# A change to a kernel

A Trainium2 kernel in raw Bass. Each change is traced through the code before it is run; then its result is given, and at the end why.

## The inputs

The reference program's inputs, by name, type and shape:

~~~text
L0_attn_x: float32 [2, 1024, 256]
L0_attn_W_qkv: float32 [768, 256]
L0_attn_b_qkv: float32 [768]
L0_attn_W_out: float32 [256, 256]
L0_attn_b_out: float32 [256]
L0_ffn_gate_w: float32 [16, 256]
L0_ffn_expert_up_w: float32 [16, 352, 256]
L0_ffn_expert_down_w: float32 [16, 256, 176]
L0_ffn_shared_up_w: float32 [704, 256]
L0_ffn_shared_down_w: float32 [256, 352]
L0_c: float32 [2, 256]
L0_wmod: float32 [256, 1536]
~~~

## The kernel

This version passes the check below. Parts that the changes do not touch are left out, as marked.

~~~python
from contextlib import ExitStack
import concourse.bass as bass
from concourse import mybir
F32 = mybir.dt.float32
F32R = mybir.dt.float32r
BF16 = mybir.dt.bfloat16
F16 = mybir.dt.float16
I32 = mybir.dt.int32
U32 = mybir.dt.uint32
ALU = mybir.AluOpType
ACT = mybir.ActivationFunctionType
AX = mybir.AxisListType
P = 128
B, S, H = 2, 1024, 256
NH, HD = 16, 16
T = B * S
KH = H // P
NT = T // P
CH = 512
NC = T // CH
TPC = CH // P
HG = 4
# ... lines 23 to 28 left out
TWO_ONES = 1.0 + 0x3F80 / 2.0 ** 23
# ... lines 30 to 32 left out
SI = 2 * EI
# ... lines 34 to 41 left out
SUP = 2 * SI
# ... lines 43 to 57 left out
SLOTS = 3
# ... lines 59 to 61 left out
PART_RUNS = ((0, 3, 0, 0), (3, 2, 0, 1), (5, 1, 0, 2))
NPR = sum(n for _, n, _, _ in PART_RUNS) * HD
NAUG = NPR + 3
# ... lines 65 to 153 left out
EARLY_RAW = {1: (11, 12), 2: (13,), 3: (14,), 4: (15, 16), 5: (17,)}
# ... lines 155 to 203 left out
    use, count = {}, {"t": 0, 0: 0, 1: 0, 2: 0}
    def book(piece, bank):
        use[piece] = (bank, count[bank])
# ... lines 207 to 257 left out
def program(nc, x, wqk, bqk, wv, bv, wout, bout, cT, wmod, wgate, wsh, wexp, qkd, modrows, hTd, xd, padd, zd, wd, out):
    with ExitStack() as ctx:
        def sem(name):
            return ctx.enter_context(nc.semaphore(name))
# ... lines 262 to 277 left out
        cE = keep.put("cE", [P, 3, KH, B], F32)
        modT = keep.put("modT", [P, 4, B], F32)
# ... lines 280 to 310 left out
        Qs, Ks, Vst = {}, {}, {}
        for i in (2, 0, 1):
            Qs[i] = att.put(f"Qs{i}", [P, S // CH, HG, CH], BF16)
            Ks[i] = att.put(f"Ks{i}", [P, HG, S], BF16)
# ... lines 315 to 319 left out
        A = AP[:, :, :, :, :].rearrange("p i a m c -> p (i a m c)").bitcast(F32)[:, 0:NIT * CH].rearrange(
            "p (q t n d) -> p q t n d", n=NIT, q=S // CH, t=TPC)
        Hx1 = nc.alloc_sbuf_tensor_at("Hx1", [P, TPC, ROWW], F32, offset=att0 + ATT + NIT * CH * 4)
        assert NIT * CH * 4 + TPC * ROWW * 4 <= 2 * 3 * 4 * CH * 2
        OT = [outs.put(f"OT{i}", [P, CH], F32) for i in range(2)]
# ... lines 325 to 340 left out
        MCOL = NROW * KH * B
        MC = raw[:, KH * 3 * H:KH * 3 * H + MCOL]
        MCg = [raw[:, KH * 3 * H + (1 + i) * MCOL:KH * 3 * H + (1 + i) * MCOL + MCOL // 2].rearrange(
            "p (m b) -> p m b", b=B) for i in range(3)]
# ... lines 345 to 364 left out
        Wog = under.put("Wog", [P, B, KH, H], F32)
        hv = under.put("hv", [P, KH, CH], F32)
        SBr = under.put("SBr", [P, B, H], F32)
        CBr = under.put("CBr", [P, B, H], F32)
# ... lines 369 to 397 left out
        GBr = late.put("GBr", [P, B, H], F32)
# ... lines 399 to 421 left out
        allb = [ctx.enter_context(nc.psum_tensor(f"bank{i}", [P, CH], F32))[:, :] for i in range(8)]
        mbank, ebank, pvb, tb = allb[0:RING], allb[RING:2 * RING], allb[6], allb[7]
        wbank = {"t": tb, 0: allb[0], 1: allb[1], 2: allb[6]}
        xbank, ubank, abank, ybank = allb[3], allb[4:6], allb[6], allb[7]
        s_up, s_out = (allb[4:6], allb[2:4]), allb[6:8]
# ... lines 427 to 433 left out
        const_done = sem("const_done")
        negc_exp = sem("negc_exp")
        silu_c = sem("silu_c")
# ... lines 437 to 443 left out
        xn_ready = sem("xn_ready")
        xnT_ps = sem("xnT_ps")
        hT_ready = sem("hT_ready")
        hT_low = sem("hT_low")
        wsplit_hi = sem("wsplit_hi")
        wsplit_lo = sem("wsplit_lo")
# ... lines 450 to 452 left out
        parts_done = [sem(f"parts_done{i}") for i in range(B)]
# ... lines 454 to 457 left out
        v_ps = sem("v_ps")
        v_read = sem("v_read")
        staged_v = [sem(f"staged_v{i}") for i in range(SLOTS)]
        staged = [sem(f"staged{i}") for i in range(SLOTS)]
# ... lines 462 to 465 left out
        aug_in = [[sem(f"aug_in{i}_{h}") for h in range(2)] for i in range(SLOTS)]
# ... lines 467 to 532 left out
        x_add = sem("x_add")
        diag_done = sem("diag_done")
        z_scaled = sem("z_scaled")
        z_ps = sem("z_ps")
        z_step = sem("z_step")
# ... lines 538 to 544 stand in the diff
            if n:
                eng.wait_ge(bank_read[bank], n)
        def was_read(eng, piece):
            bank, n = USE[piece]
            eng.wait_ge(bank_read[bank], n + 1)
# ... lines 550 to 574 left out
        def pad_experts(queue, which, lo, hi):
            queue.wait_ge(prow_ready, 1)
            queue.wait_ge(pad_kept, 16 * 4)
            _, first = nc.values_load_multi_w_load_instructions(
                prow[0:1, lo:hi], engines=(which,), min_val=0, max_val=NE * STR - P,
                skip_runtime_bounds_check_because="an expert's stretch has room for every token and the rows behind")
            for e in range(lo, hi):
                queue.dma_start(xd[bass.ds(first[e - lo], P), :], padd[e]).then_inc(pad_out, 16)
        def sums_of(i, first, n):
            if PE_PAIRS[i] == LAST_PAIR:
                return allb[i + first][:, 0:H].unsqueeze(1)
            return allb[i][:, first * H:(first + n) * H].rearrange("p (t h) -> p t h", h=H)
        def gate_of(k):
            return GBr[:, 2 * k // (NT // B), :].unsqueeze(1).broadcast_to([P, 2, H])
        def low_part(eng, ops, c, k):
            eng.wait_ge(hT_ready, 2 * (KH * c + k) + 2)
            ops.tensor_tensor(hl[c % 2][:, k, :], OT[k][:, :], hh[c % 2][:, k, :].bitcast(F32),
                              ALU.subtract).then_inc(hT_low, 1)
        def aug(queue, slot, half):
            for part in range(3):
                queue.dma_start(
                    Qs[slot][NPR + part:NPR + part + 1, half, :, :].rearrange("o j (i q) -> o (j i) q", i=TPC),
                    MT[half][part * HG * TPC:(part + 1) * HG * TPC, :]
                ).then_inc(aug_in[slot][half], 16)
        def wide(ap, n):
            return ap.unsqueeze(3).broadcast_to([P, TPC, ap.shape[2], n])
        def each(ap, n):
            return ap.unsqueeze(2).broadcast_to([P, TPC, n])
        def other(ap, n):
            return ap.unsqueeze(2).broadcast_to([P, TPC, n, ap.shape[2]])
        EARLY_ROWS = 2
        def rows_waits(eng, c, t):
# ... lines 607 to 612 left out
            if c == 1 and t == 0:
                for i in range(2):
                    eng.wait_ge(parts_out[i], 16 * 4 * PART_DMAS * B)
        def attention(body):
            for n in range(-1, NIT):
                body(n, lambda d=0, n=n: ((n + d) % SLOTS, (n + d) // SLOTS), n < 1, n == NIT - 1)
        @block.sync
        def _(sp):
# ... lines 621 to 630 left out
            sp.dma_start(Bv[:, :], bv.rearrange("(a n) -> a n", a=1).broadcast_to([P, H])).then_inc(v_in, 16)
# ... lines 632 to 635 left out
            sp.dma_start(Bo[:, :], bout.rearrange("(a n) -> a n", a=1).broadcast_to([P, H])).then_inc(w_in, 16)
# ... lines 637 to 639 left out
            def write_tile(c, i):
                b, half, m = c // (S // CH), c % (S // CH), M_ORDER[i]
# ... lines 642 to 645 left out
            def stage_half(n, slot, half):
                q, k = (qkd[t, n // NG, n % NG].rearrange("i (d j) s -> (i d) j s", j=HG) for t in range(2))
                cols = slice(half * CH, (half + 1) * CH)
                for first, count, qi, ki in PART_RUNS:
                    sp.dma_start(Qs[slot][first * HD:(first + count) * HD, half, :, :],
                                 q[qi * HD:(qi + count) * HD, :, cols]).then_inc(staged[slot], 16)
                    sp.dma_start(Ks[slot][first * HD:(first + count) * HD, :, cols],
                                 k[ki * HD:(ki + count) * HD, :, cols]).then_inc(staged[slot], 16)
            def stage(n, slot):
                for half in range(S // CH):
# ... lines 656 to 671 left out
            def keep_pads():
                sp.wait_ge(pad_made, PADS_MADE)
                zeros = PADZ[:, :].unsqueeze(1)
                sp.dma_start(padd.rearrange("e p w -> p e w")[:, :, 0:H],
                             zeros.broadcast_to([P, NE, H])).then_inc(pad_kept, 16)
                sp.dma_start(padd.rearrange("e p w -> p e w")[:, :, H:ROWW], PADM[:, 0:NE, :]).then_inc(pad_kept, 16)
                spare = xd[NE * STR:XROWS, :].rearrange("(e p) w -> p e w", p=P)
                sp.dma_start(spare[:, :, 0:H], zeros.broadcast_to([P, SPARE, H])).then_inc(pad_kept, 16)
# ... lines 680 to 697 left out
            def load_words(k):
                if k == 0:
                    sp.wait_ge(staged_v[LAST_SLOT], 16 * (1 + (NIT - 1) // SLOTS))
# ... lines 701 to 706 left out
            def load_raw(k):
                if k in (PRE, PRE + 1):
                    sp.wait_ge(pad_kept, 16 * 4)
                else:
                    sp.wait_ge(w_raw[k - 2], WORDS_OUT)
                sp.dma_start(SA[(k - PRE) % 2][:, :], wexp[k - NSH]).then_inc(w_raw[k], 16)
# ... lines 713 to 717 left out
                sp.dma_start(wd[k - PRE][:, 2 * HIW:EW], h[:, HIW:RAW].bitcast(F32)).then_inc(w_raw[k], 16)
            def load_final(k):
                place_free(k)
                sp.wait_ge(w_raw[k], WORDS_OUT)
# ... lines 722 to 727 stand in the diff
                    stage_half(0, 0, 0)
                    write_tile(0, 2)
                    write_tile(0, 3)
                    write_tile(1, 0)
# ... lines 732 to 738 left out
                    sp.wait_ge(v_read, 2 * (S // CH))
                    sp.wait_ge(const_done, N_CONST)
                    for s in range(SLOTS - 1):
# ... lines 742 to 746 left out
                    sp.dma_start(gate[:, :, :], modrows[:, 3 * H:4 * H].rearrange(
                        "(a b) h -> a b h", a=1).broadcast_to([P, B, H])).then_inc(modrow_out, 16)
# ... lines 749 to 751 left out
                    for i in range(2):
                        sp.wait_ge(parts_out[i], 16 * 4 * PART_DMAS * B)
                    sp.wait_ge(v_read, 2 * NC)
                    sp.dma_start(Wg[:, :, :], wgate).then_inc(wg_in, 16)
                    for i, dst in enumerate((SBr, CBr, GBr)):
                        sp.dma_start(dst[:, :, :], modrows[:, i * H:(i + 1) * H].rearrange(
                            "(a b) h -> a b h", a=1).broadcast_to([P, B, H])).then_inc(modrow_in, 16)
                    return
                slot = at(0)[0]
                sp.wait_ge(bank_read["t"], USE[("max", n, 1)][1] + 1)
# ... lines 762 to 774 stand in the diff
                if n == 0:
                    keep_pads()
                for k in EARLY_STORES.get(n, ()):
                    store_words(k)
# ... lines 779 to 822 left out
            for s in range(-1, SN):
                for piece in POST_SP.get(s, ()):
                    work(piece)
            for b in range(NB):
                load_block(b)
                for piece in BLOCK_SP.get(b, ()):
# ... lines 829 to 849 left out
        def _(pool):
# ... lines 851 to 854 left out
            nc.gpsimd.memset(mask[:, :], 0.0).then_inc(const_done, 1)
            nc.gpsimd.memset(Vall[:, :, :, :, HD:HD + 1], 1.0).then_inc(const_done, 1)
            nc.gpsimd.memset(Vall[:, :, :, :, HD + 1:32], 0.0).then_inc(const_done, 1)
            pool.wait_ge(ident_done, 2)
            nc.gpsimd.tensor_copy(identb[:, :], ident[:, :]).then_inc(const_done, 1)
            pool.wait_ge(const_done, 4)
# ... lines 861 to 882 stand in the diff
                if k < tiles:
                    c, i, m = S // CH + k // 4, k % 4, M_ORDER[k % 4]
                    pool.wait_ge(qk_read, 2 * k + 2)
                    if k >= 2:
# ... lines 887 to 889 left out
                if k:
                    c, m = S // CH + (k - 1) // 4, M_ORDER[(k - 1) % 4]
# ... lines 892 to 894 left out
            def setup():
# ... lines 896 to 898 left out
                for b in range(B):
                    nc.gpsimd.tensor_tensor(gbias[:, b, :], gate[:, b, :], Bo[:, :], ALU.mult).then_inc(xb_ready, 1)
                pool.wait_ge(v_read, 2 * NC)
                pool.wait_ge(parts_done[B - 1], 4 * (S // CH))
                for b in range(B):
                    for k in range(KH):
                        nc.gpsimd.tensor_tensor(Wog[:, b, k, :], Wo[:, k, :], gate[:, b, :], ALU.mult).then_inc(wog_done, 1)
            def add_bias(i):
                if i == 0:
                    pool.wait_ge(xb_ready, B)
                    pool.wait_ge(xn_ready, NT)
                if i % 4 == 0:
                    pool.wait_ge(mp_step, (2 + i // 4) * 9 + 4)
                t, b = X[:, 2 * i:2 * i + 2, :], i // (NT // 2 // B)
                nc.gpsimd.tensor_tensor(t, t, gbias[:, b, :].unsqueeze(1).broadcast_to([P, 2, H]),
# ... lines 914 to 954 left out
            def make_rows(c, t):
                n, b = c * TPC + t, c // (S // CH)
                rows_waits(pool, c, t)
                nc.gpsimd.tensor_scalar(chosen(c)[:, t, 0:H], X[:, n, :], mv2[:, t, 0:1], rstd2[:, t:t + 1],
                                        ALU.subtract, ALU.mult).then_inc(h_step, 1)
                pool.wait_ge(h_step, 2 * n + 1)
                nc.gpsimd.tensor_tensor(chosen(c)[:, t, 0:H], chosen(c)[:, t, 0:H], CBr[:, b, :], ALU.mult).then_inc(h_step, 1)
# ... lines 962 to 989 left out
            def work(piece):
# ... lines 991 to 993 left out
                if what == "bias":
# ... lines 995 to 1005 left out
            def body(n, at, first, last):
                if n == -1:
                    return
                for s in range(NS):
                    if on_diagonal(s):
                        for pair in range(HG // 2):
                            k = masked_before(s) + pair
                            pool.wait_ge(exp_done, n * (EXP * HEADS) + EXP * (HG * s + 2 * pair + 2))
                            nc.gpsimd.tensor_tensor(tick[:, k:k + 1], ident[:, 0:1], ident[:, 0:1], ALU.mult)
# ... lines 1015 to 1017 left out
                    for piece in LATE_POOL.get((n, s), ()):
                        work(piece)
                    for k in PRE_POOL.get((n, s), ()):
                        split_item(k)
            attention(body)
            for s in range(-1, SN):
                for piece in POST_POOL.get(s, ()):
# ... lines 1025 to 1035 left out
        def _(act):
            act.wait_ge(c_in, 16)
            nc.scalar.activation(cE[:, 0], cS[:, :, :], ACT.Exp, scale=-1.0).then_inc(negc_exp, 1)
# ... lines 1039 to 1045 left out
            def hT_evict(c, k):
                b = c // (S // CH)
                n = KH * c + k
                act.wait_ge(xnT_ps, n + 1)
                if n == 0:
# ... lines 1051 to 1058 stand in the diff
                                     scale=modT[:, 2 + k, b:b + 1], bias=modT[:, k, b:b + 1]).then_inc(hT_ready, 1)
            def round_tile(c, i):
                dst, src = PT[c % 2][:, part_at(M_ORDER[i], 1), M_ORDER[i], :], Rq[i % 2][:, :]
                if c < S // CH:
                    act.wait_ge(split_step, 4 * c + i + 1)
                    nc.scalar.activation(dst, src, ACT.Copy).then_inc(qk_high, 1)
                else:
                    act.wait_ge(rest_done, 4 * (c - S // CH) + i + 1)
                    nc.scalar.activation(dst, src, ACT.Copy).then_inc(round_done, 1)
            hT_evict(0, 0)
            hT_evict(0, 1)
# ... lines 1070 to 1072 left out
            for c in range(NC):
                for i, m in enumerate(M_ORDER):
                    n = 4 * c + i
                    bank = allb[QK_RING + n % QK_RING]
                    act.wait_ge(qk_ps, n + 1)
                    if c >= 2:
                        if c > 2:
                            act.wait_ge(parts_done[1], 4 * (c - 3) + i + 1)
                        nc.scalar.activation(Fq[m], bank, ACT.Identity, bias=Bqk[:, m:m + 1]).then_inc(qk_read, 1)
                        act.wait_ge(parts_out[c % 2], 16 * 4 * PART_DMAS)
                        nc.scalar.activation(PT[c % 2][:, part_at(m, 0), m, :], bank, ACT.Identity,
                                             bias=Bqk[:, m:m + 1]).then_inc(qk_read, 1)
# ... lines 1085 to 1099 stand in the diff
                if o >= 2:
                    act.wait_ge(oT_ps, o - 1)
                nc.scalar.activation(OT[qc][:, :], pvb, ACT.Copy).then_inc(ot_ready, 1)
            def copy_out(c, k):
                act.wait_ge(aT_ps, KH * c + k + 1)
# ... lines 1105 to 1111 left out
            def exponential(c):
                was_read(act, ("lg", c))
                nc.scalar.activation(rt["exp"][:, :, :], rt["logit"][:, :, :], ACT.Exp).then_inc(rexp_done, 1)
# ... lines 1115 to 1148 left out
            def body(n, at, first, last):
                if n == -1:
                    round_tile(NC - 1, 3)
                    act.wait_ge(parts_done[B - 1], 4 * (S // CH))
                    return
                for s in range(NS):
                    qc, kt = STEPS[s]
                    w = CH - (max(0, kt - TPC * qc)) * P
                    for j in range(HG):
# ... lines 1158 to 1161 left out
                        nc.scalar.activation(Pr[(2 * s + j // 2) % 4][:, j % 2, 0:w], ebank[p % RING][:, 0:w],
                                             ACT.Exp, scale=SCALE).then_inc(exp_done, EXP)
                        if j == 1:
                            for piece in LATE_ACT.get((n, s), ()):
# ... lines 1166 to 1186 left out
            for s in range(-1, SN):
                if s >= 0 and S_ORDER[s][0] == "u":
                    s_gates(*S_ORDER[s][1:])
                for piece in POST_ACT.get(s, ()):
# ... lines 1191 to 1215 left out
            def make_diagonal(i):
# ... lines 1217 to 1220 left out
                nc.scalar.activation(DG[:, i // TOPK, j, :], ident[:, :], ACT.Identity,
                                     scale=W4[:, t, j:j + 1]).then_inc(diag_done, 1)
            def scale_outputs(t):
                act.wait_ge(z_in[t], z_count(t))
                for j in range(TOPK):
                    ins = nc.scalar.activation(Z[:, t, j, :], Z[:, t, j, :], ACT.Identity, scale=W4[:, t, j:j + 1])
# ... lines 1227 to 1243 left out
        def _(dve):
            def first_statistics(c):
                k = c * LN_STEPS
                tiles = range(c * TPC, (c + 1) * TPC)
                cols = slice(c * TPC, (c + 1) * TPC)
                dve.wait_ge(x_in[c], 16)
                for t in tiles:
                    nc.vector.bn_stats(stats[:, t, :], X[:, t, :]).then_inc(ln_step, 1)
                for i, t in enumerate(tiles):
                    dve.wait_ge(ln_step, k + i + 1)
                    nc.vector.bn_aggr(mv[:, t, :], stats[:, t, :]).then_inc(ln_step, 1)
                dve.wait_ge(ln_step, k + 2 * TPC)
                nc.vector.tensor_scalar(vare[:, cols], mv[:, cols, 1], EPS, None, ALU.add).then_inc(ln_step, 1)
                dve.wait_ge(ln_step, k + 2 * TPC + 1)
                nc.vector.reciprocal(rvar[:, cols], vare[:, cols]).then_inc(ln_step, 1)
            first_statistics(0)
            def normalise_tokens(c, dst):
                for t in range(c * TPC, (c + 1) * TPC):
                    nc.vector.tensor_scalar(dst[:, t - c * TPC, :], X[:, t, :], mv[:, t, 0:1], rstd[:, t:t + 1],
                                            ALU.subtract, ALU.mult).then_inc(xn_ready, 1)
            dve.wait_ge(negc_exp, 1)
            nc.vector.tensor_scalar(cE[:, 1], cE[:, 0], 1.0, None, ALU.add).then_inc(silu_c, 1)
            dve.wait_ge(silu_c, 1)
            nc.vector.reciprocal(cE[:, 2], cE[:, 1]).then_inc(silu_c, 1)
            dve.wait_ge(silu_c, 2)
            nc.vector.tensor_tensor(cS[:, :, :], cS[:, :, :], cE[:, 2], ALU.mult).then_inc(silu_c, 1)
# ... lines 1270 to 1278 left out
            nc.vector.tensor_copy(modT[:, 0:2, :], allb[7][:, 0:4].rearrange("p (m b) -> p m b", b=B)).then_inc(mod_read, 1)
            nc.vector.tensor_scalar(modT[:, 2:4, :], allb[7][:, 4:8].rearrange("p (m b) -> p m b", b=B),
                                    1.0, None, ALU.add).then_inc(mod_read, 1)
            first_statistics(1)
            def normalise_chunk(c):
                if c >= 2:
                    dve.wait_ge(xnT_ps, KH * (c - 1))
                dve.wait_ge(rstd_done, c + 1)
                normalise_tokens(c, xn[c % 2])
            for k in range(KH):
                low_part(dve, nc.vector, 0, k)
            def rest_tile(c, i):
                m, k = M_ORDER[i], 4 * c + i
                dve.wait_ge(qk_high, 8 * c + HIGH_AT[i])
                if k >= 2:
                    dve.wait_ge(parts_done[0], k - 1)
                nc.vector.scalar_tensor_tensor(out=Rq[i % 2][:, :], in0=allb[QK_RING + k % QK_RING], scalar=Bqk[:, m:m + 1],
                                               in1=PT[c % 2][:, part_at(m, 0), m, :], op0=ALU.add,
                                               op1=ALU.subtract).then_inc(split_step, 1)
            def low_tile(c, i):
                m, k = M_ORDER[i], 4 * c + i
                dve.wait_ge(qk_high, 8 * c + ROUND_AT[i])
                nc.vector.tensor_tensor(PT[c % 2][:, part_at(m, 2), m, :], Rq[i % 2][:, :], PT[c % 2][:, part_at(m, 1), m, :],
                                        ALU.subtract).then_inc(parts_done[0], 1)
            def row_columns():
                dve.wait_ge(mod_ps, 2)
                ps = allb[2][:, 0:MCOL].rearrange("p (m b) -> p m b", b=B)
                dst = MC.rearrange("p (b m) -> p m b", b=B)
                one, two, four = KH, 2 * KH, 4 * KH
                nc.vector.tensor_copy(dst[:, 0:one], ps[:, 0:one]).then_inc(modrow_step, 1)
                nc.vector.tensor_scalar(dst[:, one:two], ps[:, one:two], 1.0, None, ALU.add).then_inc(modrow_step, 1)
                nc.vector.tensor_scalar(MCg[0], ps[:, two:four], 0.0, 2.0, ALU.is_ge, ALU.mult).then_inc(modrow_step, 1)
                nc.vector.tensor_scalar(MCg[1], ps[:, two:four], -1.0, 0.25, ALU.mult, ALU.max).then_inc(modrow_step, 1)
                dve.wait_ge(modrow_step, 4)
                nc.vector.tensor_tensor(MCg[2], ps[:, two:four], MCg[1], ALU.max).then_inc(modrow_step, 1)
                dve.wait_ge(modrow_step, 5)
                nc.vector.scalar_tensor_tensor(out=dst[:, two:four], in0=MCg[0], scalar=-1.0, in1=MCg[2],
                                               op0=ALU.add, op1=ALU.mult).then_inc(modrow_step, 1)
            def turned_rows():
                dve.wait_ge(mod_ps, 3)
                nc.vector.tensor_copy(MCT, allb[2][0:MCOL, 0:P]).then_inc(modrow_step, 1)
            def add_value_bias(c, v):
                dve.wait_ge(v_ps, 2 * c + v + 1)
                if c == 0 and v == 0:
                    dve.wait_ge(v_in, 32)
                b, kt = c // (S // CH), (c % (S // CH)) * TPC + 2 * v
                for u in range(2):
                    ins = nc.vector.tensor_tensor(
                        Vall[:, b * NG:(b + 1) * NG, kt + u, :, 0:HD],
# ... lines 1328 to 1350 stand in the diff
                if half:
                    dve.wait_ge(m_red, n * UNITS + UNITS)
                    nc.vector.tensor_tensor(src, src, mxB[:, :, :], ALU.max).then_inc(mp_step, 1)
                    dve.wait_ge(mp_step, k + 1)
# ... lines 1355 to 1360 left out
                nc.vector.tensor_scalar(MP[:, 0], v, -1.0, None, ALU.mult).then_inc(mp_step, 1)
                dve.wait_ge(mp_step, k + 1)
                nc.vector.scalar_tensor_tensor(out=mr[:, :, :], in0=v, scalar=-1.0, in1=MP[:, 0],
                                               op0=ALU.mult, op1=ALU.subtract).then_inc(mp_step, 1)
# ... lines 1365 to 1373 left out
            def normalise(o):
# ... lines 1375 to 1377 left out
                if o == 0:
                    for c in range(2):
                        dve.wait_ge(parts_out[c], 16 * 4 * PART_DMAS * B)
# ... lines 1381 to 1383 left out
                nc.vector.tensor_tensor(dst, ps[:, :, :, 0:HD], R[:, :, :].unsqueeze(3).broadcast_to([P, TPC, HG, HD]),
                                        ALU.mult).then_inc(bank_read["t"], 1)
# ... lines 1386 to 1403 left out
            def make_rows(c, t):
                n, b = c * TPC + t, c // (S // CH)
                rows_waits(dve, c, t)
                nc.vector.scalar_tensor_tensor(out=chosen(c)[:, t, 0:H], in0=X[:, n, :], scalar=mv2[:, t, 0:1],
                                               in1=CBr[:, b, :], op0=ALU.subtract, op1=ALU.mult).then_inc(h_step, 1)
                dve.wait_ge(h_step, 2 * TPC * EARLY_ROWS + n - TPC * EARLY_ROWS + 1)
                nc.vector.scalar_tensor_tensor(out=chosen(c)[:, t, 0:H], in0=chosen(c)[:, t, 0:H], scalar=rstd2[:, t:t + 1],
                                               in1=SBr[:, b, :], op0=ALU.mult, op1=ALU.add).then_inc(h_rows, 1)
# ... lines 1412 to 1414 left out
            def soften(c):
# ... lines 1416 to 1423 left out
                nc.vector.tensor_tensor(rt["logit"][:, :, :], logits, rt["max"][:, :].unsqueeze(2).broadcast_to([P, TPC, NE]),
                                        ALU.subtract).then_inc(read_of(("lg", c)), 1)
            def route(c, lo, hi):
# ... lines 1427 to 1443 left out
                step(tt, r["logit"], r["exp"], each(r["rec"], NE), ALU.mult)
# ... lines 1445 to 1448 left out
                step(tt, r["geq"], r["geq"], lowg[:, :, :].unsqueeze(1).broadcast_to([P, TPC, NGR, NGR]), ALU.mult)
# ... lines 1450 to 1453 left out
                step(tt, r["kept"].rearrange(by_group, g=NGR), score.rearrange(by_group, g=NGR),
                     wide(r["gsel"], EPG), ALU.mult)
# ... lines 1456 to 1462 left out
                step(tt, hot[:, :, :, :], iota16[:, :].unsqueeze(1).unsqueeze(1).broadcast_to([P, TPC, TOPK, NE]),
                     EF.unsqueeze(3).broadcast_to([P, TPC, TOPK, NE]), ALU.is_equal)
# ... lines 1465 to 1467 left out
                if lo <= did[0] < hi:
# ... lines 1469 to 1471 left out
                    nc.vector.tensor_tensor(pv, hot[:, :, :, :], other(prior, TOPK), ALU.mult).then_inc(
# ... lines 1473 to 1476 left out
                step(stt, out=pos[:, cols, :], in0=EF, scalar=float(STR), in1=RK[:, :, :], op0=ALU.mult, op1=ALU.add)
# ... lines 1478 to 1481 left out
                step(tt, W4[:, cols, :], r["val"][:, :, 0:TOPK], each(r["wrec"], TOPK), ALU.mult)
                assert did[0] == ROUTE_STEPS
            def totals():
# ... lines 1485 to 1490 left out
                ts(nb1[:, :], counts, 1.0 / P, (P - 1.0) / (2 * P), ALU.mult, ALU.add).then_inc(read_of(("cnt",)), 1)
# ... lines 1492 to 1497 left out
                tt(pv, nblk[:, :].unsqueeze(1).broadcast_to([P, NE, NE]), lowincl[:, :, :], ALU.mult).then_inc(tot_step, 1)
                ts(gap[:, :], nblk[:, :], -1.0, float(SLOT_ROWS), ALU.mult, ALU.add).then_inc(tot_step, 1)
# ... lines 1500 to 1504 left out
                tt(cgap[:, :], cmp[:, :], gap[:, :], ALU.mult).then_inc(tot_step, 1)
# ... lines 1506 to 1511 left out
                ts(dg[:, 0, :], ident[:, 0:NB + 1], eclip[:, 0:1], None, ALU.mult).then_inc(tot_step, 1)
                after(12)
                ts(dg[:, 1, :], ident[:, 0:NB + 1], rcol[:, 0:1], None, ALU.mult).then_inc(tot_step, 1)
            def count_sends():
# ... lines 1516 to 1518 left out
                ts(zcount, zcount, -1.0 / YRING, (YRING - 1.0) / (2 * YRING), ALU.mult, ALU.add).then_inc(tot_step, 1)
# ... lines 1520 to 1522 left out
                ts(zwait, zcount, -MAGIC, 16.0, ALU.add, ALU.mult).then_inc(tot_step, 1)
            def block_tables():
# ... lines 1525 to 1530 left out
                for i, (first, d) in enumerate(PLACE_STEPS):
                    if i > 1:
                        dve.wait_ge(tab_ready, 2 * i + 1)
                    nc.vector.tensor_scalar(by if i else moved, experts, float(first), d, ALU.is_ge, ALU.mult).then_inc(tab_ready, 1)
# ... lines 1535 to 1566 left out
                    block_tables()
                if what == "lo":
                    low_words(dve, nc.vector, piece[1])
                if what == "xl":
                    rows_low(piece[1])
# ... lines 1572 to 1578 stand in the diff
                        add_value_bias(2, v)
                    max_parts(0, 0)
                    last_v = UNITS - TPC * PER_V3
                    for u in range(DIAG_UNITS, last_v):
                        row_maximum(0, u)
                        if u == DIAG_UNITS + 2 * KH * PER_QK3 - 1:
                            max_copy(0, 0, None)
                    for v in range(2):
                        for u in range(last_v + 2 * PER_V3 * v, last_v + 2 * PER_V3 * (v + 1)):
                            row_maximum(0, u)
                        add_value_bias(NC - 1, v)
                    return
                max_parts(n, 1)
                if last:
                    max_copy(n, 1, at(-1))
                    for s in range(NS):
# ... lines 1595 to 1598 left out
                        for piece in LATE_DVE.get((n, s), ()):
                            work(piece)
                    return
                for what, i in ORDER:
                    if what == "unit":
                        row_maximum(n + 1, i)
                        for piece in UNIT_DVE.get((n, i), ()):
# ... lines 1606 to 1617 left out
            def s_multiply(c, f):
# ... lines 1619 to 1622 left out
                nc.vector.tensor_tensor(s_act[i % 2][0:n, :], s_up[i % 2][1][0:n, :], s_gate[i % 2][0:n, :],
                                        ALU.mult).then_inc(s_mult, 1)
# ... lines 1625 to 1629 left out
            def s_add(c, i):
# ... lines 1631 to 1636 left out
                nc.vector.tensor_tensor(y, s_out[i].rearrange("p (t h) -> p t h", t=2), GBr[:, c // (S // CH), :].unsqueeze(1)
                                        .broadcast_to([P, 2, H]), ALU.mult).then_inc(s_gated, 1)
# ... lines 1639 to 1646 left out
            def find_outputs(b):
                g, tmp = G[b % GRING], ytmp[b % 2]
                nc.vector.scalar_tensor_tensor(out=tmp[:, :], in0=g[:, H:H + TOPK], scalar=EBR[:, b:b + 1],
                                               in1=g[:, H + TOPK:ROWW], op0=ALU.is_equal, op1=ALU.mult).then_inc(yix_step, 1)
# ... lines 1651 to 1653 left out
            for s in range(-1, SN):
                if s >= 0 and S_ORDER[s][0] == "u":
                    s_multiply(*S_ORDER[s][1:])
                for piece in POST_DVE.get(s, ()):
# ... lines 1658 to 1662 left out
                for d in LATE_SUMS.get(s, ()):
                    s_add(*S_ORDER[d][1:])
                for piece in POST_DVE.get(s + 0.5, ()):
# ... lines 1666 to 1668 left out
            def multiply_unit(u):
# ... lines 1670 to 1675 left out
                nc.vector.tensor_tensor(a[:, 0:EI], up[:, EI:2 * EI], sg[u % 2][:, :], ALU.mult)
                nc.vector.tensor_tensor(a[:, P + 64:P + 64 + TAIL], up[:, EI + P:2 * EI], sg[u % 2][:, P:EI],
                                        ALU.mult).then_inc(a_done, 1)
# ... lines 1679 to 1684 left out
            def add_pair(i, k):
# ... lines 1686 to 1691 left out
                nc.vector.tensor_tensor(z[:, :, 0, :], z[:, :, 0, :], gate_of(k), ALU.mult).then_inc(z_step, 1)
                dve.wait_ge(z_step, ADD_STEPS * i + 3)
                nc.vector.tensor_tensor(X[:, two, :], X[:, two, :], z[:, :, 0, :], ALU.add).then_inc(z_step, 1)
            def finish(i, first, n):
                k = PE_PAIRS[i]
                t = slice(2 * k + first, 2 * k + first + n)
                dve.wait_ge(z_ps, 2 * i + first + n)
                nc.vector.tensor_tensor(Z[:, t, 0, :], sums_of(i, first, n), gate_of(k)[:, 0:n, :], ALU.mult).then_inc(s_gated, 1)
                dve.wait_ge(s_gated, 2 * NC + i + first + 1)
                nc.vector.tensor_tensor(X[:, t, :], X[:, t, :], Z[:, t, 0, :], ALU.add).then_inc(fin_done, 1)
            for s in range(-1, NB + 2):
# ... lines 1703 to 1708 left out
                for piece in BLOCK_DVE.get(s, ()):
# ... lines 1710 to 1717 left out
            for first in range(2):
                finish(PE_PAIRS.index(LAST_PAIR), first, 1)
        @block.tensor
        def _(pe):
            def modulation(ms, bank):
                for n, m in enumerate(ms):
                    for k in range(KH):
                        ins = nc.tensor.matmul(bank[:, n * B:(n + 1) * B], Wm[:, k, m * P:(m + 1) * P],
                                               cS[:, k, :], start=(k == 0), stop=(k == KH - 1))
                ins.then_inc(mod_ps, 1)
            def turn_columns():
                pe.wait_ge(modrow_step, 6)
                nc.tensor.transpose(allb[2][0:MCOL, 0:P], MC, ident[:, :]).then_inc(mod_ps, 1)
# ... lines 1731 to 1736 left out
            def unread_products(n):
                for _ in range(n):
                    nc.tensor.matmul(allb[QK_RING], Wqkh[:, 0, 0:P], Wqkh[:, 0, :], start=True, stop=True)
            def turn(c):
                for k in range(KH):
                    n = KH * c + k
                    pe.wait_ge(xn_ready, TPC * (c + 1))
                    if n >= KH:
                        pe.wait_ge(hT_ready, 2 * (n - KH + 1))
                    for t in range(TPC):
                        ins = nc.tensor.transpose(allb[k][:, t * P:(t + 1) * P], xn[c % 2][:, t, k * P:(k + 1) * P], ident[:, :])
                    ins.then_inc(xnT_ps, 1)
            def score_unit(n, slot, u):
# ... lines 1750 to 1756 left out
                nc.tensor.matmul(mbank[u % RING][:, 0:w], Qs[slot][0:NPR, i // TPC, j, (i % TPC) * P:(i % TPC + 1) * P],
                                 Ks[slot][0:NPR, j, k0:k0 + w], start=not diag, stop=True,
                                 skip_group_check=True).then_inc(m_ps, 1)
            pe.wait_ge(mod_in, 16)
            pe.wait_ge(silu_c, 3)
            modulation(range(4), allb[7])
# ... lines 1763 to 1766 left out
            for c in range(NC):
                pe.wait_ge(hT_low, KH * (c + 1))
                if c == 0:
                    pe.wait_ge(wsplit_lo, 1)
                if c == NC - 1:
                    pe.wait_ge(staged[0], 16 * STAGE_DMAS)
                for i, m in enumerate(M_ORDER):
                    n = 4 * c + i
                    if n >= QK_RING:
                        if n - QK_RING < 4 * (S // CH):
                            pe.wait_ge(split_step, n - QK_RING + 1)
                        else:
                            pe.wait_ge(qk_read, 2 * (n - QK_RING - 4 * (S // CH) + 1))
                    for k in range(KH):
                        for a, (w, h) in enumerate(((Wqkh, hh), (Wqkh, hl), (Wqkl, hh))):
                            ins = nc.tensor.matmul(allb[QK_RING + n % QK_RING], w[:, k, m * P:(m + 1) * P],
                                                   h[c % 2][:, k, :], start=(k == 0 and a == 0),
                                                   stop=(k == KH - 1 and a == 2))
                        if k == KH - 1:
                            ins.then_inc(qk_ps, 1)
                        if c == NC - 1:
                            for u in range(PER_QK3):
# ... lines 1789 to 1794 stand in the diff
                        turn_max()
                if c == 0:
                    pe.wait_ge(wsplit_lo, 2)
                    pe.wait_ge(mod_read, 2)
                for v in range(2):
                    if c:
                        pe.wait_ge(v_read, 2 * (c - 1) + v + 1)
                    if c == NC - 1 and v == 1:
                        pe.wait_ge(bank_read["t"], USE[("max", 0, 0)][1] + 1)
                    for u in range(2):
                        t0 = (2 * v + u) * P
                        for k in range(KH):
                            for a, (h, w) in enumerate(((hh, Wvh), (hl, Wvh), (hh, Wvl))):
                                ins = nc.tensor.matmul(allb[6 + v][:, u * H:(u + 1) * H], h[c % 2][:, k, t0:t0 + P],
# ... lines 1809 to 1812 left out
                        if c == 2:
                            if v == 0 and u == 0:
                                pe.wait_ge(hT_ready, 2 * KH * NC)
                                pe.wait_ge(modrow_step, 7)
                                pe.wait_ge(const_done, N_CONST)
                                pe.wait_ge(staged[0], 16 * STAGE_DMAS // 2)
                            for w in range(PER_V2):
                                score_unit(0, 0, PER_V2 * (2 * v + u) + w)
# ... lines 1821 to 1831 stand in the diff
                for t in range(TPC):
                    ins = nc.tensor.transpose(tb[:, t * P:(t + 1) * P], OT[o % 2][:, t * P:(t + 1) * P], ident[:, :])
                ins.then_inc(oT_ps, 1)
            def products(n, slot, s):
# ... lines 1836 to 1849 left out
            def scores(n, slot, turn, p):
# ... lines 1851 to 1857 left out
                nc.tensor.matmul(ebank[p % RING][:, 0:CH - q0], Ks[slot][0:NAUG, j, kt * P:(kt + 1) * P],
                                 Qs[slot][0:NAUG, qc, j, q0:CH], start=True, stop=True).then_inc(e_ps, 1)
            def turn_attention(c, k):
                b, qc = c // (S // CH), c % (S // CH)
# ... lines 1862 to 1869 left out
            def project(c, i):
# ... lines 1871 to 1873 left out
                if c == 0 and i == 0:
                    pe.wait_ge(wog_done, B * KH)
                for u in range(2):
                    t = 2 * i + u
                    for k in range(KH):
                        ins = nc.tensor.matmul(bank_of(("pj", c, i))[:, u * H:(u + 1) * H], AT[:, k, t * P:(t + 1) * P],
                                               Wog[:, c // (S // CH), k, :], start=(k == 0), stop=(k == KH - 1))
# ... lines 1881 to 1901 left out
            def count_earlier(c):
# ... lines 1903 to 1909 left out
                for n in range(c * TPC + TPC - 1):
                    first = max(0, n + 1 - c * TPC)
                    ins = nc.tensor.matmul(
                        bank[:, first * NE:TPC * NE].rearrange("p (t e) -> p t e", e=NE), ones[:, :],
                        SEL[:, n, :].unsqueeze(1).broadcast_to([P, TPC - first, NE]), start=False,
# ... lines 1915 to 1927 left out
            def work(piece):
# ... lines 1929 to 1940 left out
                    turn_out(2 * NIT - 1)
                if what == "cnt":
                    count_all()
                if what == "tab":
# ... lines 1945 to 1951 stand in the diff
                pe.wait_ge(staged_v[slot], turn * 16 + 16)
                if not last:
                    pe.wait_ge(staged[nxt], nxt_turn * (16 * STAGE_DMAS) + 16 * STAGE_DMAS)
                if last:
                    pe.wait_ge(m_red, NIT * UNITS)
                for what, i in ORDER:
                    if what == "scores":
                        scores(n, slot, turn, i)
# ... lines 1960 to 1965 stand in the diff
                            turn_max_waits(n + 1, 0)
                        if i >= 0:
                            products(n, slot, i)
                        elif n:
# ... lines 1970 to 1974 left out
                    if what == "late":
                        if last and i == LAST_OUT:
                            turn_out(2 * n)
                        for piece in LATE_PE.get((n, i), ()):
                            work(piece)
            attention(body)
            products(NIT - 1, (NIT - 1) % SLOTS, NS - 1)
            pe.wait_ge(exp_done, NIT * EXP * HEADS)
            def s_multiply(c, f):
# ... lines 1984 to 1991 left out
                for g in range(2):
                    for k in range(KH):
                        first = k * SUP + g * SI + f * P
                        for m, (w, x_c) in enumerate(((first, x_high[:, k, :]), (first, x_low[:, k, :]), (SHW + first, x_high[:, k, :]))):
# ... lines 1996 to 1998 left out
            def down_parts(c, i, u, features):
                one = c == NC - 1
                tokens = slice((2 * i + u) * P, (2 * i + u + 1) * P)
                for f in features:
                    n, at, w = FEATS[f], (FC * c + f) % AHR, KH * SUP + f * H
                    for m, (a, first) in enumerate(((s_ah, w), (s_ah, SHW + w), (s_al, w))):
                        ins = nc.tensor.matmul(s_out[i][:, u * H:(u + 1) * H], a[at][0:n, tokens], Wsh[0:n, first:first + H],
# ... lines 2006 to 2037 left out
            def idle_products(s):
# ... lines 2039 to 2041 left out
                else:
                    was_read(pe, ("cnt",))
                    to = allb[0]
                for i in range(IDLE_PE[s]):
                    nc.tensor.matmul(to[:, :], Wsh[:, 0:P], Wsh[:, P:P + CH], start=True, stop=True)
            for s in range(-1, SN):
# ... lines 2048 to 2051 left out
                for piece in POST_PE.get(s, ()):
# ... lines 2053 to 2056 left out
            def words(b, first, n):
                return W[:, bass.ds(expert[b] + NSH, 1), first:first + n].rearrange("p a n -> p (a n)")
            def up_unit(u):
# ... lines 2060 to 2071 left out
                for k in range(KH):
                    for n, (x_part, first) in enumerate(((xh, 0), (xh, HIW), (xl, 0))):
                        ins = nc.tensor.matmul(ubank[u % 2][:, 0:2 * EI], x_part[u % 2][:, k * P:(k + 1) * P],
                                               words(u, first + k * 2 * EI, 2 * EI), start=(k == 0 and n == 0),
# ... lines 2076 to 2120 left out
def kernel(**inputs):
# ... lines 2122 to 2162 left out
    args.append(nc.dram_tensor("qk_parts", (2, B, NG, N_PARTS, HD * HG, S), BF16, kind="Internal").ap())
    args.append(nc.dram_tensor("mod_rows", (B, NROW * H), F32, kind="Internal").ap())
    args.append(nc.dram_tensor("turned_rows", (NC, P, KH * CH), F32, kind="Internal").ap())
# ... lines 2166 to 2172 left out
    return r.results[0]["out"].reshape(B, S, H)
~~~

## The check

Each version is built for the chip and then run in the instruction-level simulator with its race detector on. The run must end, and the outputs must be finite and agree with the reference within bounds. A version can fail by a data race, a semaphore race, a deadlock, NaN or inf, wrong values, a read of memory that it has not written, or a refusal by the build. The simulator fills memory that was never written with NaN and refuses most reads of bytes that still belong to an earlier tile.

## Change 1, to the kernel above

~~~diff
--- before.py
+++ after.py
@@ -538,7 +538,8 @@
         fin_done = sem("fin_done")
         out_done = sem("out_done")
         W_DMAS = 3
-        N_CONST = 5 + SLOTS
+        ONES_MADE = 6
+        N_CONST = ONES_MADE + 16 * SLOTS
         block = ctx.enter_context(nc.Block())
         def before(eng, piece):
             bank, n = USE[piece]
@@ -722,6 +723,11 @@
                 sp.dma_start(W[:, PLACE[k], :].bitcast(F32), wd[k - PRE]).then_inc(w_raw[k], 16)
             def body(n, at, first, last):
                 if n == -1:
+                    sp.wait_ge(const_done, ONES_MADE)
+                    for i in range(SLOTS):
+                        first = 0 if i else 1
+                        sp.dma_start(Ks[i][NPR:NAUG, first:HG, :],
+                                     Ks[0][NPR:NAUG, 0:1, :].broadcast_to([NAUG - NPR, HG - first, S])).then_inc(const_done, 16)
                     write_tile(0, 0)
                     write_tile(0, 1)
                     sp.wait_ge(parts_out[0], 16 * 2 * PART_DMAS)
@@ -762,13 +768,13 @@
                 aug(sp, slot, 1)
                 for k in EARLY_LOADS.get(n, ()):
                     load_words(k)
+                for k in EARLY_RAW.get(n, ()):
+                    load_raw(k)
                 if n + SLOTS - 1 < NIT:
                     sp.wait_ge(e_ps, n * HEADS + 1)
                     sp.wait_ge(pv_done, n * NS + 1)
                     stage(n + (SLOTS - 1), (slot + SLOTS - 1) % SLOTS)
                     stage_values(n + (SLOTS - 1), (slot + SLOTS - 1) % SLOTS)
-                for k in EARLY_RAW.get(n, ()):
-                    load_raw(k)
                 if not last:
                     sp.wait_ge(bank_read["t"], USE[("max", n + 1, 0)][1] + 1)
                     aug(sp, (slot + 1) % SLOTS, 0)
@@ -861,22 +867,13 @@
             nc.gpsimd.affine_select(out=mask[:, :], in_=mask[:, :], compare_op=ALU.is_ge, fill=NEG,
                                     base=0, pattern=[[-1, P]], channel_multiplier=1).then_inc(const_done, 1)
             pool.wait_ge(const_done, 5)
-            def ones_rows(i):
-                for j in range(HG):
-                    ins = nc.gpsimd.memset(Ks[i][NPR:P, j, :].bitcast(F32), TWO_ONES)
-                ins.then_inc(const_done, 1)
             pool.wait_ge(xn_ready, TPC)
-            ones_rows(0)
-            pool.wait_ge(const_done, 6)
+            nc.gpsimd.memset(Ks[0][NPR:P, 0, :].bitcast(F32), TWO_ONES).then_inc(const_done, 1)
+            pool.wait_ge(const_done, ONES_MADE)
             pool.wait_ge(wsplit_hi, 1)
             nc.gpsimd.tensor_tensor(Wqkl[:, :, :], Wqk, Wqkh[:, :, :].bitcast(F32), ALU.subtract).then_inc(wsplit_lo, 1)
             pool.wait_ge(wsplit_hi, 2)
             nc.gpsimd.tensor_tensor(Wvl[:, :, :], Wv, Wvh[:, :, :].bitcast(F32), ALU.subtract).then_inc(wsplit_lo, 1)
-            pool.wait_ge(wsplit_lo, 2)
-            pool.wait_ge(xn_ready, 2 * TPC)
-            ones_rows(1)
-            ones_rows(2)
-            pool.wait_ge(const_done, N_CONST)
             pool.wait_ge(parts_done[0], 4 * (S // CH))
             tiles = 4 * (NC - S // CH)
             for k in range(tiles + 1):
@@ -1051,8 +1048,9 @@
                     act.wait_ge(mod_read, 2)
                 if c:
                     act.wait_ge(hT_low, n - KH + 1)
-                nc.scalar.activation(OT[k][:, :], allb[k], ACT.Identity,
-                                     scale=modT[:, 2 + k, b:b + 1], bias=modT[:, k, b:b + 1]).then_inc(hT_ready, 1)
+                if c < NC - 1:
+                    nc.scalar.activation(OT[k][:, :], allb[k], ACT.Identity,
+                                         scale=modT[:, 2 + k, b:b + 1], bias=modT[:, k, b:b + 1]).then_inc(hT_ready, 1)
                 if c >= 2:
                     act.wait_ge(v_ps, 2 * (c - 1))
                 nc.scalar.activation(hh[c % 2][:, k, :], allb[k], ACT.Identity,
@@ -1085,15 +1083,21 @@
                     else:
                         nc.scalar.activation(PT[c % 2][:, part_at(m, 0), m, :], bank, ACT.Identity,
                                              bias=Bqk[:, m:m + 1]).then_inc(qk_high, 1)
+                    if i == 1 and c == NC - 2:
+                        hT_evict(c + 1, 0)
+                        hT_evict(c + 1, 1)
                     if i:
                         round_tile(c, i - 1)
                     elif c > 2:
                         round_tile(c - 1, 3)
                     if i == 3 and c < S // CH:
                         round_tile(c, i)
-                    if i == 0 and c + 2 < NC:
+                    if i == c + 2 and c + 2 < NC:
                         root_first(c + 2)
-                    if i in (1, 2) and c + 1 < NC:
+                        if c + 2 == NC - 1:
+                            act.wait_ge(silu_c, 3)
+                            nc.scalar.activation(cE[:, 0], cE[:, 2], ACT.Exp, scale=-1.0)
+                    if i in (1, 2) and c + 1 < NC - 1:
                         hT_evict(c + 1, i - 1)
             def evict(o, qc):
                 act.wait_ge(pv_done, (o - qc) * (NS // 2) + (TPC if qc == 0 else NS))
@@ -1328,23 +1332,38 @@
                         allb[6 + v][:, u * H:(u + 1) * H].rearrange("p (g j d) -> p g j d", g=NG, j=HG),
                         Bv[:, :].rearrange("p (g j d) -> p g j d", g=NG, j=HG), ALU.add)
                 ins.then_inc(v_read, 1)
+            def full_row(k):
+                b, n = B - 1, KH * (NC - 1) + k
+                dve.wait_ge(xnT_ps, n + 1)
+                nc.vector.tensor_scalar(OT[k][:, :], allb[k], modT[:, 2 + k, b:b + 1], modT[:, k, b:b + 1],
+                                        ALU.mult, ALU.add).then_inc(hT_ready, 1)
             normalise_chunk(1)
             first_statistics(2)
-            for c in range(S // CH):
-                rest_tile(c, 0)
-                for i in range(1, 4):
-                    rest_tile(c, i)
-                    low_tile(c, i - 1)
-                    if i < 3:
-                        low_part(dve, nc.vector, c + 1, i - 1)
-                normalise_chunk(c + 2)
-                low_tile(c, 3)
-                for v in range(2):
-                    add_value_bias(c, v)
-                if c == 0:
-                    first_statistics(3)
-                    row_columns()
-            turned_rows()
+            rest_tile(0, 0)
+            for i in range(1, 4):
+                rest_tile(0, i)
+                low_tile(0, i - 1)
+                if i < 3:
+                    low_part(dve, nc.vector, 1, i - 1)
+            normalise_chunk(2)
+            low_tile(0, 3)
+            add_value_bias(0, 0)
+            rest_tile(1, 0)
+            add_value_bias(0, 1)
+            rest_tile(1, 1)
+            low_tile(1, 0)
+            low_part(dve, nc.vector, 2, 0)
+            rest_tile(1, 2)
+            low_tile(1, 1)
+            low_part(dve, nc.vector, 2, 1)
+            rest_tile(1, 3)
+            low_tile(1, 2)
+            first_statistics(3)
+            low_tile(1, 3)
+            normalise_chunk(3)
+            for v in range(2):
+                add_value_bias(1, v)
+            row_columns()
             def max_parts(n, half):
                 k = n * 9 + 4 * half
                 src = mxA[:, half * TPC:(half + 1) * TPC, :]
@@ -1572,7 +1591,9 @@
             def body(n, at, first, last):
                 if n == -1:
                     for k in range(KH):
+                        full_row(k)
                         low_part(dve, nc.vector, NC - 1, k)
+                    turned_rows()
                     for v in range(2):
                         for u in range(v * DIAG_UNITS // 2, (v + 1) * DIAG_UNITS // 2):
                             row_maximum(0, u)
@@ -1789,6 +1810,8 @@
                                 score_unit(0, 0, DIAG_UNITS + PER_QK3 * (KH * i + k) + u)
                     if i == 1 and c + 1 < NC:
                         turn(c + 1)
+                    if i == 3 and c == NC - 2:
+                        turn_columns()
                     if i == 1 and c == NC - 1:
                         pe.wait_ge(v_read, 2 * c)
                         turn_max_waits(0, 0)
@@ -1821,11 +1844,9 @@
                         if c == NC - 1:
                             for w in range(PER_V3):
                                 score_unit(0, 0, UNITS - PER_V3 * (TPC - 2 * v - u) + w)
-                if c == 0:
+                if c == 1:
                     pe.wait_ge(w_in, 16 * W_DMAS)
                     modulation(ROW_BLOCKS, allb[2])
-                if c == 1:
-                    turn_columns()
             def turn_out(o):
                 pe.wait_ge(ot_ready, o + 1)
                 before(pe, ("out", o))
@@ -1945,7 +1966,6 @@
                     spread_tables()
             def body(n, at, first, last):
                 if n == -1:
-                    pe.wait_ge(v_read, 2 * NC)
                     pe.wait_ge(qk_read, 2 * 4 * (NC - S // CH))
                     return
                 (slot, turn), (nxt, nxt_turn) = at(0), at(1)
@@ -1960,6 +1980,8 @@
                     if what == "unit" and not last:
                         score_unit(n + 1, nxt, i)
                     if what == "products":
+                        if n == 0 and i == 0:
+                            pe.wait_ge(v_read, 2 * NC)
                         if i == 0:
                             turn_max_waits(n, 1)
                         if i == 5 and not last:
~~~

### Trace

1. Hunks in order.
 - Constants: `N_CONST = ONES_MADE + 16 * SLOTS` = 6 + 48 = 54.
 - sp, n = -1: three broadcast DMAs fill `Ks[i][NPR:NAUG]`, partitions 96 to 98, incrementing `const_done`.
 - sp: `load_raw` moves ahead of staging.
 - Pool: one memset of `Ks[0][NPR:P, 0, :]`; `ones_rows` and three waits go.
 - ACT, `hT_evict`: no write of `OT[k]` for c = 3.
 - ACT loop: both evictions of chunk 3 at c = 2, i = 1; `root_first` at i == c + 2; a spare Exp into `cE[:, 0]`.
 - DVE: new `full_row`; the loop over c is unrolled and reordered; `row_columns` and `turned_rows` come later.
 - PE: `turn_columns` at c = 2, i = 3; `modulation(ROW_BLOCKS, allb[2])` at c = 1; the `v_read` wait moves to the first products.

2. Can `const_done` be met by the wrong increments? Pool gives mask 1, Vall 2 and 3, identb 4, affine_select 5, memset 6. The DMAs follow `sp.wait_ge(const_done, ONES_MADE)`, so none adds before 6. Waits for 54 need all three full counts. Closed by that sp wait.

3. Are the ones rows complete? The memset writes 512 F32 words, which are 1024 bf16 ones, on head 0. DMA i = 0 copies head 0 to heads 1 to 3; i = 1 and 2 write all four heads. `scores` reads only `0:NAUG`, so partitions 99 to 127 of the other heads are not needed there. Staging writes partitions 0 to 95. The source repeats by a broadcast, which is allowed; the destination names each byte once. Rebinding `first` is harmless because the branch returns.

4. Removed with `ones_rows(1)` and `(2)` are waits on `wsplit_lo` 2 and `xn_ready` 2*TPC. Whether `Ks[1]` or `Ks[2]` shares bytes with earlier buffers lies in omitted allocation lines. No finding rests on this.

5. Does the moved `load_raw` deadlock? `EARLY_RAW` still follows `EARLY_LOADS` and precedes `EARLY_STORES` within each n. `load_raw(11)` at n = 1 waits for `pad_kept` 64, issued at n = 0 by `keep_pads` and by lines partly omitted. The order against stores is unchanged. No cycle is visible.

6. Row modulation. PE fills `allb[2]` after chunk 1's V products (`mod_ps` 2). DVE reaches `row_columns` after `add_value_bias(1, 1)`, which needs `v_ps` 4, already given by then. PE `turn_columns` at c = 2, i = 3 needs `modrow_step` 6, which `row_columns` supplies. DVE `turned_rows` needs `mod_ps` 3 and supplies step 7, which PE awaits in V of c = 2 before `score_unit` uses the bank. No cycle.

7. `root_first(3)` comes at c = 1, i = 3, after `round_tile(1, 3)`. DVE runs `rest_tile(1, 3)`, `low_tile(1, 2)`, `first_statistics(3)`, then `low_tile(1, 3)`. ACT's wait for `split_step` 8 precedes the statistics without depending on them, and the statistics depend on nothing ACT does later. The Exp into `cE[:, 0]` follows `silu_c` 3, so the old reader of `cE[:, 0]` has finished.

8. Chunk 3 eviction. Before the change `hT_ready` came only from ACT, in the order OT0, hh0, OT1, hh1 per chunk, so a count named exact writes. Chunks 0 to 2 leave 12. Now ACT gives A0 (`hh[1][:, 0]`) and A1 (`hh[1][:, 1]`), and DVE gives D0 and D1 from `full_row`.

9. Is `low_part(dve, nc.vector, NC - 1, 0)` protected? It waits for `eng.wait_ge(hT_ready, 2 * (KH * c + k) + 2)` = 14. D0 + A0 make 14; A0 + A1 make 14 too. D1 is issued after this wait, so `hh` k = 0 is always complete. `OT[0]` is not: with A0 and A1 counted, the wait passes while D0 is still in the DVE pipe, and the subtraction reads `OT[0]` directly after its write.

10. Does another line order A1 after D0? ACT's k = 1 eviction waits for `xnT_ps` 8, `act.wait_ge(hT_low, n - KH + 1)` = 6, and `v_ps` 4. `hT_low` 6 comes from `low_part(2, 1)`, earlier on DVE than `full_row(0)`. `xnT_ps` and `v_ps` come from PE. Nothing waits for D0, so both combinations are possible.

11. Does DVE program order close it? The Trainium skill's VectorE page says the drain does not make a same-engine read-after-write safe without a semaphore. The kernel agrees in practice: `first_statistics` waits on `ln_step` between dependent DVE instructions. So the wait for 14 is the needed guard, and it is ambiguous.

12. For k = 1 the wait is for 16. All four increments are then required, so that read is sound. PE's `hT_ready` 2*KH*NC = 16 is sound as well. Only the wait for 14 is ambiguous.

13. PSUM: after `xnT_ps` 7, ACT reads `allb[0]` for `hh` and DVE reads it in `full_row(0)`, with no ordering between them. The Trainium skill's PSUM page counts two readers of one bank and quadrant among collisions. That is a second fault of the data-race kind, dependent on timing and on how the detector treats two reads. Likely timing: PE finishes `turn(3)` while ACT still reads tile 9 for `Fq` and `PT`, so D0 may well precede A1 in the actual run. The unordered increments remain in any run.

14. PE's moved `v_read` 8 wait stands before `products(0, ..., 0)`. `scores` uses `ebank`, banks `RING` to `2*RING`; `pvb` is bank 6 and the V results are in 6 and 7. The printed lines show no earlier use in the body that conflicts.

15. Weighing: deadlock is not found, and the arithmetic of `full_row` equals the ACT form. The fault is the wait for 14, which A0 + A1 or A0 + D0 can meet, from two engines that nothing orders. It exists on every schedule as a semaphore ambiguity; the stale `OT[0]` and the bank collision follow only on some. The forecast is a semaphore race at `hT_ready`, with a data race on `OT[0]` or `allb[0]` the next most likely report.

Verdict before the run: it fails with a semaphore race (chance of passing: 12 in 100).

### Result

The version failed with a data race.

~~~text
PsumBankConflict: PSUM bank conflict (core 0): Activation READ(bank0) and the earlier DVE READ(bank0) both use PSUM bank 0, partitions 0-31, and nothing orders them: the earlier instruction is DVE instruction #98 and engine Activation is only synchronized with DVE instructions through #87.
Prior Instruction I-5297 : DVE TensorScalarPtr wait:S[xnT_ps]>=7 out=[dt.float32@OT0_97_set:[[512, 128], [1, 512]]] in=[dt.float32@bank0_set:[[512, 128], [1, 512]], dt.float32@modT_52_set+5:[[8, 128], [1, 1]], dt.float32@modT_52_set+1:[[8, 128], [1, 1]]] op0=AluOpType.mult reverse0=False op1=AluOpType.add reverse1=False apply_transpose=False is_tensor_scalar_addr=False is_scalar_tensor_tensor=False is_tensor_tensor_scan=False negate_second_output=False  update:S[hT_ready]++1
Current Instruction I-2978 : ACT Activation wait:S[v_ps]>=4 out=[dt.float32r@hh1_100_set:[[1024, 128], [1, 512]]] in=[dt.float32@bank0_set:[[512, 128], [1, 512]], dt.float32@modT_52_set+1:[[8, 128], [1, 1]], dt.float32@modT_52_set+5:[[8, 128], [1, 1]], 0] func=ActivationFunctionType.Identity  update:S[hT_ready]++1
~~~

## Trying a fix

Step 13 found it: the DVE instruction with `xnT_ps` 7 is `full_row(0)`, the Activation with `v_ps` 4 is the `hh` eviction, both reading bank 0. A repair must order each pair per bank; alternating the `hT_ready` increments also cures the ambiguous 14 of steps 9 to 12.

~~~diff
--- before.py
+++ after.py
@@ -1054,4 +1054,6 @@
                 if c >= 2:
                     act.wait_ge(v_ps, 2 * (c - 1))
+                if c == NC - 1:
+                    act.wait_ge(hT_ready, 2 * n)
                 nc.scalar.activation(hh[c % 2][:, k, :], allb[k], ACT.Identity,
                                      scale=modT[:, 2 + k, b:b + 1], bias=modT[:, k, b:b + 1]).then_inc(hT_ready, 1)
@@ -1335,4 +1337,5 @@
             def full_row(k):
                 b, n = B - 1, KH * (NC - 1) + k
+                dve.wait_ge(hT_ready, 2 * n + 1)
                 dve.wait_ge(xnT_ps, n + 1)
                 nc.vector.tensor_scalar(OT[k][:, :], allb[k], modT[:, 2 + k, b:b + 1], modT[:, k, b:b + 1],
~~~

`hT_ready` now climbs in one order: ACT 13, DVE 14, ACT 15, DVE 16, so banks 0 and 1 each have one reader at a time and 14 means `OT[0]` and `hh` are complete. ACT now stalls inside c = 2 for `full_row(0)`, but DVE's preceding work needs nothing later from ACT, so no cycle is visible. A later fault hidden in the reordered loads or left-out lines is the main risk. Chance of passing: 75 in 100.

The patched version passed the check.

The pass confirms an order between the two readers of `allb[0]` and of `allb[1]`; the patched version was not run on a chip. The patch cures the fault. It gives up all overlap among the four chunk 3 instructions. For k = 0 the new ACT wait for 12 is already met by ACT's own earlier increments. No run tested either wait alone.

## Why change 1 failed

The rule that decides the case is the PSUM page's: two engines on one bank and quadrant must be ordered, "reads against reads included". Before the change both reads of `allb[k]` for chunk 3 were on ACT, whose own sequence kept them apart. ACT's wait for `hT_low` 5 reaches only to `low_part(2, 0)`. Its wait for `xnT_ps` 7 reaches further, through PE's wait for `xn_ready` 16, to the last instruction of `normalise_chunk(3)`. Four instructions of `add_value_bias` and six of `row_columns` stand between that one and `full_row(0)`, which fits the message's #87 and #98. No wait reaches `full_row(0)` itself.

A chip would be harmed whenever the reads overlap: the PSUM page measured ScalarE-read with VectorE-read raising `PSUM_COLLISION`, and colliding readers mostly get wrong data.

The trace in hindsight. Step 13 had the exact pair, `allb[0]` read by ACT and by `full_row(0)`, "with no ordering between them". It then demoted it to "dependent on timing and on how the detector treats two reads". The page it cites settles two reads, and the message shows the check goes by missing order rather than by overlap in time. Step 13 also left out the matching pair on `allb[1]`. Its timing of D0 against A1 bears on the count of 14 and not on bank 0, where D0's partner is A0.

Step 15 ranked wrongly. The wait for 14 stands in `low_part`, after `full_row(0)`, while the conflict arises at ACT's k = 0 eviction. The bank conflict should have led.

The ambiguity of 14 in steps 8 to 11 follows from the code: A0 + A1 or D0 + A0 meet it, the former possibly with `OT[0]` still unwritten. No run shows whether the checker would report it. The patched version does not have it, since 14 there needs A0 and D0.

To carry over. When one of two reads of a PSUM bank moves from one engine to another, check that a semaphore wait, direct or through other engines, orders the two reads, because ScalarE and VectorE reads of one bank and quadrant collide. A shared producer count such as `xnT_ps` does not order its two consumers against each other.
